# A change to a kernel

A Trainium2 kernel in raw Bass. Each change is traced through the code before it is run; then its result is given, and at the end why.

## The inputs

From the reference program:

~~~python
kernel_name = 'mk_metaformer_d2_conv_nhwc512_r4_b62b75'
~~~

The reference program's inputs, by name, type and shape:

~~~text
x: float32 [2, 16, 64, 128]
L0_conv_pos_bias: float32 [8, 64, 7]
L0_conv_W_qkv: float32 [128, 384]
L0_conv_W_out: float32 [128, 128]
L0_ffn_gate_w: float32 [8, 128]
L0_ffn_gate_b: float32 [8]
L0_ffn_sw1: float32 [2, 512, 128]
L0_ffn_sb1: float32 [2, 512]
L0_ffn_sw2: float32 [2, 128, 512]
L0_ffn_sb2: float32 [2, 128]
L0_ffn_rw1: float32 [8, 512, 128]
L0_ffn_rb1: float32 [8, 512]
L0_ffn_rw2: float32 [8, 128, 512]
L0_ffn_rb2: float32 [8, 128]
L1_conv_mask: float32 [1, 16, 1, 64, 64]
L1_conv_Wq: float32 [128, 128]
L1_conv_bq: float32 [128]
L1_conv_Wk: float32 [128, 128]
L1_conv_bk: float32 [128]
L1_conv_Wv: float32 [128, 128]
L1_conv_bv: float32 [128]
L1_conv_Wp: float32 [128, 128]
L1_conv_bp: float32 [128]
L1_conv_pos_bias: float32 [8, 64, 64]
L1_ffn_gate_w: float32 [8, 128]
L1_ffn_base_w1: float32 [8, 256, 128]
L1_ffn_spline_w1: float32 [8, 256, 128, 8]
L1_ffn_scaler_w1: float32 [8, 256, 128]
L1_ffn_base_w2: float32 [8, 256, 128]
L1_ffn_spline_w2: float32 [8, 256, 128, 8]
L1_ffn_scaler_w2: float32 [8, 256, 128]
L1_ffn_base_w3: float32 [8, 128, 256]
L1_ffn_spline_w3: float32 [8, 128, 256, 8]
L1_ffn_scaler_w3: float32 [8, 128, 256]
~~~

## The kernel

This version passes the check below. Parts that the changes do not touch are left out, as marked.

~~~python
from contextlib import ExitStack
import concourse.bass as bass
import numpy as np
from concourse import mybir
F32 = mybir.dt.float32
U32 = mybir.dt.uint32
F32R = mybir.dt.float32r
I32 = mybir.dt.int32
ACT = mybir.ActivationFunctionType
ALU = mybir.AluOpType
X = mybir.AxisListType.X
P = 128
TOKENS = 2048
TILES = TOKENS // P
GROUP = 4
TURNS = TILES // GROUP
HEADS = 8
DK = 16
PAIRS = HEADS // 2
BLK = 64
# ... lines 21 to 23 left out
EXPERTS = 8
SHARED = 2
FF0 = 512
CH0 = FF0 // P
ROW0 = 2 * FF0 + CH0
FF1 = 256
CH1 = FF1 // P
BASES = 8
# ... lines 32 to 37 left out
SCAL1 = SCAL12 + CH1 * P
CHOICES = 2
SLOT_TILES = CHOICES * TOKENS // P + EXPERTS - 1
SPARE = P
PAIRED = CHOICES * TILES
# ... lines 43 to 60 left out
    def __init__(self, sem, per_turn, credit=0):
        self.sem, self.per_turn, self.credit = sem, per_turn, credit
# ... lines 63 to 67 left out
    def __init__(self, sem, times=1, unroll=2, before=2):
        self.sem, self.times, self.unroll = sem, times, unroll
# ... lines 70 to 72 left out
    def wait(self, eng, turn, n, part=None):
# ... lines 74 to 76 left out
    def __init__(self, eng, sem, turn=0, per_turn=0, done=0):
        self.eng, self.sem, self.turn, self.per_turn, self.done = eng, sem, turn, per_turn, done
# ... lines 79 to 82 left out
def layer_norm_stats(sb, sem, tag, x_sb, eps, stats=None, arrivals=None):
    taken = stats is not None
    if not taken:
        stats = sb(f"{tag}_stats", [P, TILES, 6])
# ... lines 87 to 110 left out
def attention(nc, sem, tag, x_sb, consts, load, arrived, keys, bias_of, fill, w, eps, next_stats,
              x_stats=None, x_arrivals=None):
    V_BUFFERS = 8
# ... lines 114 to 116 left out
    with ExitStack() as own:
        def sb(name, shape, dt=F32):
            return own.enter_context(nc.sbuf_tensor(f"{tag}_{name}", shape, dt))
        def two(name, shape):
            return [sb(f"{name}{i}", shape) for i in range(2)]
        def ps(name, shape):
            return own.enter_context(nc.psum_tensor(f"{tag}_{name}", shape, F32))
        moments, rstd, stats_vector, stats_scalar = layer_norm_stats(sb, sem, "ln", x_sb, eps, x_stats, x_arrivals)
        xn = two("xn", [P, P])
# ... lines 126 to 168 left out
        added = sem("added")
        measured = sem("measured")
# ... lines 171 to 181 left out
        with nc.Block() as block:
# ... lines 183 to 186 left out
            def _(eng):
# ... lines 188 to 203 left out
                def score(n):
# ... lines 205 to 207 left out
                    for b in range(2):
                        for hp in range(PAIRS):
                            rows = slice(2 * DK * hp, 2 * DK * (hp + 1))
                            mm = eng.matmul(ps_S[:, hp, 0, b * BLK:(b + 1) * BLK],
# ... lines 212 to 215 left out
                def turn_probs(n):
                    after(eng, norm_p, n)
                    after(eng, probsT_ok, n - 1)
                    for hp in range(PAIRS):
                        mm = eng.transpose(ps_P[:, hp, :], weights[n % 2][:, 2 * hp:2 * hp + 2, :], ident)
                    mm.then_inc(probs_turned, 1)
                @stage
                def mix(n):
# ... lines 224 to 228 left out
                    for hp in range(PAIRS):
                        cols = slice(2 * DK * hp, 2 * DK * (hp + 1))
                        for b in range(2):
                            rows = slice(b * BLK, (b + 1) * BLK)
                            for r in range(2):
                                mm = eng.matmul(ps_Z[cols, b, 0, 0:BLK], v[n % V_BUFFERS][rows, r, cols],
# ... lines 235 to 249 left out
            def _(eng):
# ... lines 251 to 265 left out
                def scale_q(n):
                    after(eng, proj, n)
                    after(eng, scored, n - 2)
                    for r in range(2):
                        q = ps_qkv[:, 0, :].rearrange("p (b i) -> p b i", b=2)
                        if bq is not None:
                            ins = eng.activation(q_heads[n % 2][:, :, r, :], q, ACT.Identity, scale=q_scale[:, r:r + 1],
                                                 bias=q_bias[:, r:r + 1])
                        else:
                            ins = eng.activation(q_heads[n % 2][:, :, r, :], q, ACT.Copy, scale=q_scale[:, r:r + 1])
# ... lines 276 to 285 left out
                def copy_v(n):
# ... lines 287 to 290 left out
                    for r in range(2):
                        heads = "p (h r c) -> p h r c"
                        ins = eng.activation(v[n % V_BUFFERS][:, r, :].rearrange(heads, r=2, c=DK)[:, :, r, :],
# ... lines 294 to 314 left out
            def _(eng):
# ... lines 316 to 333 left out
                def add_bp(n):
                    after(eng, normed, n)
                    eng.sem_inc(gate, 1)
                    eng.tensor_tensor(x_sb[:, n, :], x_sb[:, n, :], bp, ALU.add).then_inc(based, 1)
# ... lines 338 to 343 left out
            def _(eng):
# ... lines 345 to 350 left out
                eng.tensor_scalar(q_scale[:, :], half, DK ** -0.5, None, ALU.mult).then_inc(ready, 1)
# ... lines 352 to 384 left out
                def add_out(n):
# ... lines 386 to 388 left out
                    eng.tensor_tensor(x_sb[:, n, :], x_sb[:, n, :], ps_out, ALU.add).then_inc(added, 1)
                @stage
                def measure(n):
                    after(eng, added, n)
                    eng.sem_inc(gate, 1)
                    eng.bn_stats(next_stats[:, n, :], x_sb[:, n, :]).then_inc(measured, 1)
                for i in range(TILES + LAST):
# ... lines 396 to 399 left out
                    measure(i - 7)
                    invert_sums(i - 4)
                    add_bias(i - 2)
                eng.wait_ge(measured, TILES)
def rank_experts(eng, chain, sb, scores, earlier, tag):
# ... lines 405 to 413 left out
    chain.after(eng.tensor_tensor(level[:, :, :, :], level[:, :, :, :], first, ALU.mult))
    chain.after(eng.tensor_tensor(above[:, :, :, :], above[:, :, :, :], level[:, :, :, :], ALU.add))
    chain.after(eng.tensor_reduce(rank[:, :, :], above[:, :, :, :], X, ALU.add))
# ... lines 417 to 468 stand in the diff
    best = sb(f"{tag}_best", [P, CHOICES, TILES])
    level = sb(f"{tag}_level", wide)
    first = sb(f"{tag}_first", [P, TILES])
    others = sb(f"{tag}_others", wide)
    order = smaller_first.unsqueeze(1).to_broadcast(wide)
    for k in range(CHOICES):
        if k == 1:
            chain.after(eng.scalar_tensor_tensor(others[:, :, :], choice[:, 0, :, :], far, scores, ALU.mult, ALU.add))
# ... lines 477 to 479 left out
        chain.after(eng.tensor_tensor(level[:, :, :], level[:, :, :], order, ALU.mult))
# ... lines 481 to 484 left out
def gelu_experts(nc, ctx, x_sb, consts, d, splines, wt, gate, b2, pos1, mask1, s_w, s_small, lane_hot, window_bias,
                 normed_dram, routed_dram, to_clear, stats):
    ident = consts[:, C_ID:C_ID + P]
    with ExitStack() as own:
        def sb(name, shape, dt=F32):
            return own.enter_context(nc.sbuf_tensor(f"f0_{name}", shape, dt))
        def ps(name, shape):
            return own.enter_context(nc.psum_tensor(f"f0_{name}", shape, F32))
        def sem(name):
            return ctx.enter_context(nc.semaphore(f"f0_{name}"))
        ALL = EXPERTS + SHARED
        X_BUFFERS = 6
# ... lines 497 to 499 left out
        moments, rstd, stats_vector, stats_scalar = layer_norm_stats(sb, sem, "ln", x_sb, 1e-5, stats)
        xn = sb("xn", [P, TILES, P])
        nT = sb("nT", [P, TILES, P])
# ... lines 503 to 509 stand in the diff
        goes_on = sb("goes_on", [P, EXPERTS, TILES])
        picked = sb("picked", [P, CHOICES, TILES, EXPERTS])
        base = sb("base", wide)
# ... lines 513 to 516 left out
        before = sb("before", [P, EXPERTS, EXPERTS])
# ... lines 518 to 521 left out
        slot = sb("slot", [P, CHOICES, TILES])
        slot_i = sb("slot_i", [P, CHOICES, TILES], I32)
        lane = sb("lane", [P, CHOICES, TILES])
        begins = sb("begins", [P, CHOICES, TILES])
        in_tile = sb("in_tile", [P, CHOICES, TILES, SLOT_TILES + 1])
        entry = sb("entry", [P, CHOICES, TILES, SLOT_TILES + 1], F32R)
        empty = sb("empty", [P, SLOT_TILES])
        rows = sb("rows", [P, CHOICES, TILES], U32)
        tokens = sb("tokens", [P, SLOT_TILES], U32)
# ... lines 531 to 536 stand in the diff
        ps_dn = [ps(f"ps_dn{i}", [P, GROUP, P]) for i in range(3)]
        ps_t = ps("ps_t", [P, GROUP, P])
        ps_lists = ps("ps_lists", [P, GROUP * P])
        ps_g, ps_before, ps_total = (ps_lists[:, i * P:(i + 1) * P].rearrange("p (t e) -> p t e", e=EXPERTS)
                                     for i in range(3))
        ps_slots = ps_lists[:, 3 * P:3 * P + SLOT_TILES + 1]
        turning = [ps_t, ps_dn[0]]
        ps_xT = [ps_t[:, 0, :], ps_lists[:, 0:P]]
        ps_h = [p[:, :].rearrange("p (a b) -> p a b", a=CH0) for p in ps_up[0:2]]
        ps_y = [ps_dn[i][:, 0, :] for i in range(2)]
        STEPS = SHARED * TURNS
# ... lines 548 to 557 left out
        mixT_out = sem("mixT_out")
# ... lines 559 to 562 left out
        up = sem("up")
        acted = sem("acted")
        down = sem("down")
        added = sem("added")
# ... lines 567 to 572 stand in the diff
        h_summed = sem("h_summed")
        h_ok = sem("h_ok")
        y_summed = sem("y_summed")
        y_ok = sem("y_ok")
# ... lines 577 to 585 stand in the diff
                for s in to_clear:
                    eng.sem_clear(s)
                eng.wait_ge(normed, TILES)
                eng.dma_start(normed_dram[0:TOKENS, :].rearrange("(t p) c -> p t c", p=P), xn[:, :, :]).then_inc(kept, 16)
                eng.dma_start(normed_dram[TOKENS:, :], xn[:, 0, :]).then_inc(kept, 16)
                def lot(n):
                    return eng.value_load(lots[0:1, n:n + 1], min_val=SHARED, max_val=ALL - 1)
                def fetch(n):
# ... lines 594 to 597 left out
                    if n < W_BUFFERS:
                        eng.dma_start(wr[b][:, :], d["experts0"][bass.ds(now, 1), :, :]).then_inc(in_w[b], 16)
                        return
                    eng.wait_ge(y_summed, n - W_BUFFERS + 1)
                    with eng.If(now != lot(n - W_BUFFERS)):
                        eng.dma_start(wr[b][:, :], d["experts0"][bass.ds(now, 1), :, :]).then_inc(in_w[b], 16)
                    with eng.Else():
                        eng.sem_inc(in_w[b], 16)
                def store(n):
                    if n >= 0:
                        eng.wait_ge(y_ok, n + 1)
# ... lines 609 to 627 stand in the diff
                for g in range(TURNS + 1):
                    if g >= 1:
                        eng.wait_ge(turned_out, g)
                    if g < TURNS:
                        for t in range(GROUP):
                            eng.wait_ge(normed, g * GROUP + t + 1)
                            mm = eng.transpose(turning[g % 2][:, t, :], xn[:, g * GROUP + t, :], ident)
                        mm.then_inc(turned, 1)
                    if g >= 1:
                        for t in range((g - 1) * GROUP, g * GROUP):
                            mm = eng.matmul(ps_g[:, t, :], nT[:, t, :], gate[:, 0:EXPERTS], start=True, stop=True)
                mm.then_inc(gated, 1)
                def go_up(s):
                    a, g = divmod(s, TURNS)
                    eng.wait_ge(s_w[a], 16)
                    for c in range(CH0):
                        i = s * CH0 + c
                        if i >= 3:
                            eng.wait_ge(acted, i + 1 - 3)
                        eng.matmul(ps_up[i % 3][:, :], wt[a][:, c * P:(c + 1) * P],
                                   nT[:, g * GROUP:(g + 1) * GROUP, :], start=True, stop=True).then_inc(up, 1)
                def go_down(s):
                    a, g = divmod(s, TURNS)
# ... lines 651 to 661 stand in the diff
                    if g >= 1:
                        eng.wait_ge(mixT_out, g)
# ... lines 664 to 677 stand in the diff
                    eng.matmul(ps_total, consts[:, C_ONES:C_ONES + P], chosen[:, :, :], start=True, stop=True)\
                       .then_inc(counted, 1)
                def list_slots():
                    for i in range(PAIRED):
                        k, t = divmod(i, TILES)
                        eng.wait_ge(hot, i + 1)
                        mm = eng.matmul(ps_slots, lane_hot[:, k, t, :], entry[:, k, t, :],
                                        start=(i == 0), stop=(i == PAIRED - 1))
                    mm.then_inc(listed, 1)
                for s in range(TURNS):
# ... lines 688 to 692 left out
                go_down(TURNS - 1)
                list_slots()
                def turn_x(n):
                    if n < SLOT_TILES:
                        eng.wait_ge(in_x[n % X_BUFFERS], 16 * (n // X_BUFFERS + 1))
                        if n >= 2:
                            eng.wait_ge(x_copied, n - 1)
                        eng.transpose(ps_xT[n % 2], slot_x[n % X_BUFFERS][:, :], ident).then_inc(x_turned, 1)
                def slot_up(n):
                    if n < SLOT_TILES:
# ... lines 703 to 707 left out
                        for c in range(CH0):
                            mm = eng.matmul(ps_h[n % 2][:, c, :], wr[b][:, c * P:(c + 1) * P], slot_xT[n % 2][:, :],
                                            start=True, stop=True)
                        mm.then_inc(h_summed, 1)
                def slot_down(n):
                    if n >= 0:
# ... lines 714 to 716 left out
                        for c in range(CH0):
                            mm = eng.matmul(ps_y[n % 2], slot_h[n % 2][:, c, :],
                                            wr[n % W_BUFFERS][:, FF0 + c * P:FF0 + (c + 1) * P],
                                            start=(c == 0), stop=(c == CH0 - 1))
                        mm.then_inc(y_summed, 1)
                eng.wait_ge(acted, TURNS * CH0)
                for n in range(2):
                    turn_x(n)
                eng.wait_ge(added, TURNS)
                for n in range(SLOT_TILES + 1):
                    slot_up(n)
                    turn_x(n + 2)
                    slot_down(n - 1)
                eng.wait_ge(h_ok, SLOT_TILES)
# ... lines 731 to 743 stand in the diff
                for g in range(TURNS):
                    eng.wait_ge(turned, g + 1)
                    eng.activation(nT[:, g * GROUP:(g + 1) * GROUP, :], turning[g % 2][:, :, :], ACT.Copy)\
# ... lines 747 to 750 left out
                def gelus(s):
                    a = s // TURNS
                    if s >= 2:
                        eng.wait_ge(down, s - 1)
                    for c in range(CH0):
                        i = s * CH0 + c
# ... lines 757 to 759 left out
                def copy_mix(g):
                    eng.wait_ge(mixT_mm, g + 1)
                    eng.activation(mixT[:, g * GROUP:(g + 1) * GROUP, :], ps_t[0:ALL, :, :], ACT.Copy)\
                       .then_inc(mixT_out, 1)
                for s in range(TURNS):
                    gelus(s)
                def copy_x(n):
                    if n < SLOT_TILES:
                        eng.wait_ge(x_turned, n + 1)
# ... lines 769 to 771 left out
                def slot_gelu(n):
                    if n < SLOT_TILES:
                        b = n % W_BUFFERS
                        eng.wait_ge(h_summed, n + 1)
                        if n >= 2:
                            eng.wait_ge(y_summed, n - 1)
                        for c in range(CH0):
                            ins = eng.activation(slot_h[n % 2][:, c, :], ps_h[n % 2][:, c, :], ACT.Gelu,
                                                 bias=wr[b][:, 2 * FF0 + c:2 * FF0 + c + 1])
                        ins.then_inc(h_ok, 1)
                def copy_y(n):
                    if n >= 0:
                        b = n % Y_BUFFERS
                        eng.wait_ge(y_summed, n + 1)
# ... lines 786 to 788 left out
                for n in range(2):
                    copy_x(n)
                for n in range(SLOT_TILES + 1):
# ... lines 792 to 802 stand in the diff
                    if n < SLOT_TILES:
                        if n >= X_BUFFERS:
                            eng.wait_ge(x_turned, n - X_BUFFERS + 1)
                        eng.sem_inc(gate_sem, 1)
                        eng.indirect_dma_start(out=slot_x[n % X_BUFFERS][:, :], out_offset=None, in_=normed_dram,
# ... lines 808 to 827 stand in the diff
                    gather_back(m)
            @block.vector
            def _(eng):
# ... lines 831 to 835 left out
                eng.tensor_scalar(smaller_first[:, :], starts[:, 0:EXPERTS], -1.0, float(EXPERTS * P), ALU.mult, ALU.add)
                stats_vector(eng)
                for t in range(TILES):
                    eng.tensor_scalar(xn[:, t, :], x_sb[:, t, :], moments[:, t, 0:1], rstd[:, t:t + 1],
                                      ALU.subtract, ALU.mult).then_inc(normed, 1)
                splines.prepare(eng, 0)
# ... lines 842 to 852 left out
                choice, weight = top_two(eng, chain, sb, probs[:, :, :], -4.0, smaller_first[:, :], "route")
                eng.tensor_tensor(chosen[:, :, :], choice[:, 0, :, :], choice[:, 1, :, :], ALU.add).then_inc(chosen_ok, 1)
                def add_shared(s):
                    eng.wait_ge(down, s + 1)
                    if s >= 1:
                        eng.wait_ge(added, s)
                    g = s % TURNS
                    at = slice(g * GROUP, (g + 1) * GROUP)
                    eng.tensor_tensor(x_sb[:, at, :], x_sb[:, at, :], ps_dn[s % 3][:, :, :], ALU.add)\
                       .then_inc(added, 1)
# ... lines 863 to 910 left out
                chain.after(eng.tensor_scalar(empty[:, :], found, 0.0, consts[:, C_SPARE:C_END], ALU.is_equal, ALU.mult))
                eng.scalar_tensor_tensor(tokens[:, :], found, -1.0, empty[:, :], ALU.add, ALU.add).then_inc(tokens_ok, 1)
                for s in range(1, TURNS):
                    add_shared(s)
                eng.tensor_copy(rows[:, :, :], slot[:, :, :]).then_inc(tokens_ok, 1)
                eng.tensor_tensor(mix[:, :, SHARED:], chosen[:, :, :], probs[:, :, :], ALU.mult).then_inc(mixed, 1)
                for e in range(1, 4):
                    splines.prepare(eng, e)
                shape = [P, PAIRS, 2, BLK]
                for n in range(WINDOWS // 2):
                    ins = eng.tensor_tensor(window_bias[:, n, :, :].rearrange("p (h b) k -> p h b k", b=2),
# ... lines 922 to 947 stand in the diff
        eng.matmul(ps_idle[:, :], consts[:, C_ID:C_ID + P], consts[:, 0:GROUP * P], start=True, stop=True)
def route(nc, ctx, x_sb, consts, d, normed_dram, out, slots, lots, stats):
    ident = consts[:, C_ID:C_ID + P]
    with ExitStack() as own:
        def sb(name, shape, dt=F32):
            return own.enter_context(nc.sbuf_tensor(f"rt_{name}", shape, dt))
        def ps(name, shape):
            return own.enter_context(nc.psum_tensor(f"rt_{name}", shape, F32))
        def sem(name):
            return ctx.enter_context(nc.semaphore(f"rt_{name}"))
        moments, rstd, stats_vector, stats_scalar = layer_norm_stats(sb, sem, "ln", x_sb, 1e-5, stats)
        wide = [P, TILES, EXPERTS]
        xn = sb("xn", [P, TILES, P])
# ... lines 961 to 964 left out
        choice = [sb(f"choice{k}", wide) for k in range(CHOICES)]
# ... lines 966 to 972 left out
        before = sb("before", [P, EXPERTS, EXPERTS])
# ... lines 974 to 1003 left out
        stored = sem("stored")
        s_chain = sem("chain")
        with nc.Block() as block:
            @block.sync
            def _(eng):
                eng.dma_start(gate[:, :], d["gate1"]).then_inc(s_gate, 16)
                eng.dma_start(out[0:TOKENS, :].rearrange("(t p) c -> p t c", p=P), x_sb[:, :, :]).then_inc(stored, 16)
                eng.dma_start(out[TOKENS:, :], x_sb[:, 0, :]).then_inc(stored, 16)
                eng.wait_ge(normed, TILES)
                eng.dma_start(normed_dram[0:TOKENS, :].rearrange("(t p) c -> p t c", p=P), xn[:, :, :])\
                   .then_inc(stored, 16)
                eng.dma_start(normed_dram[TOKENS:, :], xn[:, 0, :]).then_inc(stored, 16)
                eng.wait_ge(stored, 4 * 16)
            @block.tensor
            def _(eng):
                keep_busy(eng, ps_idle, consts, 2)
                eng.wait_ge(s_gate, 16)
                for g in range(TURNS + 1):
                    if g >= 1:
                        eng.wait_ge(turned_out, g)
                    if g < TURNS:
                        for t in range(GROUP):
                            eng.wait_ge(normed, g * GROUP + t + 1)
                            mm = eng.transpose(ps_t[:, t, :], xn[:, g * GROUP + t, :], ident)
                        mm.then_inc(turned, 1)
                    if g >= 1:
                        for t in range((g - 1) * GROUP, g * GROUP):
                            mm = eng.matmul(ps_g[:, t, :], nT[:, t, :], gate[:, :], start=True, stop=True)
                mm.then_inc(gated, 1)
# ... lines 1033 to 1039 left out
                for i in range(PAIRED):
                    k, t = divmod(i, TILES)
                    eng.wait_ge(hot, i + 1)
                    mm = eng.matmul(ps_slots[:, :, :], lane_hot[:, k, t, :], entry[:, k, t, :, :],
# ... lines 1044 to 1055 left out
            def _(eng):
# ... lines 1057 to 1135 left out
                weight = slots[:, :, 1].bitcast(F32)
# ... lines 1137 to 1149 left out
def spline_experts(nc, ctx, consts, ident, normed_dram, out, d, splines, slots, lots):
    with ExitStack() as own:
        def sb(name, shape, dt=F32):
            return own.enter_context(nc.sbuf_tensor(f"kan_{name}", shape, dt))
        def ps(name, shape):
            return own.enter_context(nc.psum_tensor(f"kan_{name}", shape, F32))
        def sem(name):
            return ctx.enter_context(nc.semaphore(f"kan_{name}"))
# ... lines 1158 to 1164 left out
        slot_x = [sb(f"slot_x{i}", [P, P]) for i in range(2)]
# ... lines 1166 to 1194 left out
        in_x, in_12, in_3 = pair("in_x"), pair("in_12", 2), pair("in_3", 2)
# ... lines 1196 to 1206 left out
        FIRST = 2
# ... lines 1208 to 1221 left out
        with nc.Block() as block:
            @block.sync
            def _(eng):
                base = d["experts1"].rearrange("e p r -> (e p) r")
                def fetch_weights(turn, n, prepared, buffer, table, base_buffer, base_table, arrived):
# ... lines 1227 to 1238 left out
                    with eng.Else():
                        eng.sem_inc(arrived.of(n), arrived.each)
                def fetch12(turn, n):
                    if exists(turn, n):
                        px.used.wait(eng, turn, n - 2)
                        eng.sem_inc(gate, 1)
                        at = BASES * 2 * FF1
                        fetch_weights(turn, n, lambda rows: rows, w12[n % 2][:, 0:at], splines.w12_dram,
                                      w12[n % 2][:, at:], lambda rows: rows[:, at:W12], in_12)
                def fetch3(turn, n):
                    if exists(turn, n):
                        ph.used.wait(eng, turn, n - 2)
                        eng.sem_inc(gate, 1)
                        w = w3[n % 2][:, :].rearrange("p (k c) -> p k c", k=CH1)
                        at = BASES * P
# ... lines 1254 to 1260 stand in the diff
                fetch12(0, 1)
                fetch3(0, 0)
                fetch3(0, 1)
# ... lines 1264 to 1269 left out
            def _(eng):
                for c in (px.turned, px.used, ph.used):
                    c.give_credit(eng)
                def turn_x(turn, n):
                    if exists(turn, n):
                        in_x.wait(eng, turn, n)
                        px.copied.wait(eng, turn, n - 2)
                        eng.transpose(ps_x[n % 2][:, :], slot_x[n % 2][:, :], ident).then_inc(px.turned.sem, 1)
                def layers12(turn, n):
                    if exists(turn, n):
# ... lines 1280 to 1283 left out
                        for m in range(2 * CH1):
                            for c in range(FEAT):
                                rhs = px.f[n % 2][:, c, :] if c < BASES else px.s[n % 2][:, :]
                                at = 2 * c * FF1 + m * P
                                mm = eng.matmul(ps_h[n % 2][:, m, :], w12[n % 2][:, at:at + P], rhs,
                                                start=(c == 0), stop=(c == BASES))
                        mm.then_inc(px.used.sem, 1)
                def layer3(turn, n):
                    if exists(turn, n):
# ... lines 1293 to 1296 left out
                        for i in range(CH1 * FEAT):
# ... lines 1298 to 1300 left out
                            mm = eng.matmul(ps_y[n % 2][:, :], lhs, w3[n % 2][:, i * P:(i + 1) * P],
                                            start=(i == 0), stop=(i == CH1 * FEAT - 1))
                        mm.then_inc(ph.used.sem, 1)
# ... lines 1304 to 1317 left out
            def _(eng):
# ... lines 1319 to 1323 left out
                def spread(part, turn, n):
                    part.copied.wait(eng, turn, n)
                    part.ready.wait(eng, turn, n - 2)
                    for j in range(FOLDS):
                        ins = eng.activation(part.t[n % 2][:, j, :], part.u[n % 2][:, :], ACT.Abs,
                                             bias=biases[:, j:j + 1], scale=KNOTS_PER_UNIT)
                    ins.then_inc(part.spread.sem, 1)
# ... lines 1331 to 1364 left out
                def store(turn, n):
                    if exists(turn, n):
                        ph.used.wait(eng, turn, n)
                        out_y.wait(eng, turn, n - 2)
                        slots_ok.wait(eng, turn, n)
                        eng.activation(y_sb[n % 2][:, :], ps_y[n % 2][:, :], ACT.Copy, scale=slots_y[n % 2][:, 1:2].bitcast(F32))\
                           .then_inc(y_ok.sem, 1)
# ... lines 1372 to 1393 left out
            def _(eng):
# ... lines 1395 to 1404 left out
                def bases(part, turn, n):
# ... lines 1406 to 1414 left out
                    for j in range(FOLDS):
                        ins = eng.scalar_tensor_tensor(part.f[n % 2][:, j, :], part.u[n % 2][:, :],
# ... lines 1417 to 1446 left out
            def _(eng):
                for c in (tokens_ok, slots_ok, out_y):
                    c.give_credit(eng)
                def gather_x(turn, n):
                    if exists(turn, n):
# ... lines 1452 to 1457 left out
                        eng.indirect_dma_start(out=slot_x[n % 2][:, :], out_offset=None, in_=normed_dram,
                                               in_offset=bass.IndirectOffsetOnAxis(ap=tokens_x[n % 2][:, 0:1], axis=0))\
                           .then_inc(in_x.of(n), 16)
# ... lines 1461 to 1464 left out
                def landed_y(turn, n):
                    if exists(turn, n):
                        scattered.wait(eng, turn, n)
                        eng.sem_inc(out_y.sem, 1)
                def scatter_y(turn, n):
                    if exists(turn, n):
                        y_ok.wait(eng, turn, n)
                        slots_ok.wait(eng, turn, n)
                        eng.sem_inc(gate, 1)
# ... lines 1474 to 1489 left out
def build(nc, d, out, stop=9):
    with ExitStack() as ctx:
        def sb(name, shape, dt=F32):
            return ctx.enter_context(nc.sbuf_tensor(name, shape, dt))
        def sem(name):
            return ctx.enter_context(nc.semaphore(name))
        x_sb = sb("x_sb", [P, TILES, P])
        consts = sb("consts", [P, C_END])
        ident = consts[:, C_ID:C_ID + P]
        stats = sb("stats", [P, TILES, 6])
        w0_sb = sb("w0_sb", [P, 4 * P])
        s_x = [sem(f"s_x{g}") for g in range(TURNS)]
# ... lines 1502 to 1511 left out
        routed_dram = nc.dram_tensor("routed_dram", (SLOT_TILES * P, P), F32).ap()
        with nc.sbuf_tensor("lane_hot", [P, CHOICES, TILES, P], F32R) as lane_hot:
# ... lines 1514 to 1518 left out
        splines = SplineWeights(lambda name, shape: prepared.enter_context(nc.sbuf_tensor(f"sw_{name}", shape, F32)),
                                lambda name: sem(f"sw_{name}"), d, w12_dram, w3_dram)
        with ExitStack() as early:
            def early_sb(name, shape):
                return early.enter_context(nc.sbuf_tensor(name, shape, F32))
            wt = [early_sb(f"wt{i}", [P, ROW0]) for i in range(SHARED)]
            gate0 = early_sb("gate0", [P, 2 * EXPERTS])
            b2 = early_sb("b2", [EXPERTS + SHARED, P])
# ... lines 1527 to 1530 left out
            with ExitStack() as own:
# ... lines 1532 to 1534 left out
                def load0(eng):
                    for g in range(TURNS):
                        at = slice(g * GROUP, (g + 1) * GROUP)
                        eng.dma_start(x_sb[:, at, :], d["x"].rearrange("(t p) c -> p t c", p=P)[:, at, :])\
# ... lines 1539 to 1542 left out
                    eng.dma_start(pads0[:, :, :], d["pads0"]).then_inc(s_w0, 16)
                    eng.dma_start(gate0[:, :], d["gate0"]).then_inc(s_small, 16)
                    eng.dma_start(b2[:, :], d["b2"]).then_inc(s_small, 16)
                    eng.dma_start(pos1[:, :, :], d["pos1"]).then_inc(s_small, 16)
# ... lines 1547 to 1553 stand in the diff
                    eng.wait_ge(s_w0, 48)
                def fill0(eng, logits):
                    for lg in logits:
                        eng.tensor_copy(lg[:, :, BLK:BLK + 2 * NEIGH], pads0[:, :, :]).then_inc(filled, 1)
                    eng.wait_ge(filled, len(logits))
                attention(nc, attention_sem, "a0", x_sb, consts, load0, arrived0, BLK + 2 * NEIGH,
                          lambda n: bias0[:, :, :], fill0,
                          {n: w0_sb[:, i * P:(i + 1) * P] for i, n in enumerate(("wq", "wk", "wv", "wo"))}, 1e-6, stats,
                          x_arrivals=s_x)
            gelu_experts(nc, ctx, x_sb, consts, d, splines, wt, gate0, b2, pos1, mask1, s_w, s_small, lane_hot, window_bias,
                         normed_dram, routed_dram, attention_sems.values(), stats)
        with ExitStack() as own:
            w1_sb = own.enter_context(nc.sbuf_tensor("w1_sb", [P, 4 * P + 2], F32))
            bp_row = own.enter_context(nc.sbuf_tensor("bp_row", [P, P], F32))
            bv_col = own.enter_context(nc.sbuf_tensor("bv_col", [P, 1], F32))
            s_w1 = sem("s_w1")
            def load1(eng):
# ... lines 1571 to 1576 stand in the diff
                pass
            w = {n: w1_sb[:, i * P:(i + 1) * P] for i, n in enumerate(("wq", "wk", "wv", "wo"))}
            w |= {"bq": w1_sb[:, 4 * P:4 * P + 1], "bk": w1_sb[:, 4 * P + 1:4 * P + 2],
                  "bv": bv_col[:, :], "bp": bp_row[:, :]}
            attention(nc, attention_sem, "a1", x_sb, consts, load1, arrived1, BLK,
                      lambda n: window_bias[:, n % (WINDOWS // 2), :, :],
                      fill1, w, 1e-6, stats, stats)
        prepared.close()
        route(nc, ctx, x_sb, consts, d, normed_dram, out, slots, lots, stats)
        spline_experts(nc, ctx, consts, ident, normed_dram, out, d, splines, slots, lots)
# ... lines 1587 to 1652 left out
~~~

## The check

Each version is built for the chip and then run in the instruction-level simulator with its race detector on. The run must end, and the outputs must be finite and agree with the reference within bounds. A version can fail by a data race, a semaphore race, a deadlock, NaN or inf, wrong values, a read of memory that it has not written, or a refusal by the build. The simulator fills memory that was never written with NaN and refuses most reads of bytes that still belong to an earlier tile.

## Change 1, to the kernel above

~~~diff
--- before.py
+++ after.py
@@ -417,52 +417,53 @@
     return rank
 class SplineWeights:
     FIRST = BASES * 2 * FF1
+    BUFFERS = 3
     def __init__(self, sb, sem, d, w12_dram, w3_dram):
         self.d, self.w12_dram, self.w3_dram = d, w12_dram, w3_dram
-        self.raw = [sb(f"raw{i}", [P, self.FIRST + CH1 * BASES * P]) for i in range(2)]
-        self.scal = [sb(f"scal{i}", [P, SCAL1]) for i in range(2)]
-        self.loaded = [sem(f"loaded{i}") for i in range(2)]
-        self.stored = [sem(f"stored{i}") for i in range(2)]
-        self.scaled = [sem(f"scaled{i}") for i in range(2)]
-        self.folded = [sem(f"folded{i}") for i in range(2)]
+        self.raw = [sb(f"raw{i}", [P, self.FIRST + CH1 * BASES * P]) for i in range(self.BUFFERS)]
+        self.scal = [sb(f"scal{i}", [P, SCAL1]) for i in range(self.BUFFERS)]
+        self.loaded = [sem(f"loaded{i}") for i in range(self.BUFFERS)]
+        self.stored = [sem(f"stored{i}") for i in range(self.BUFFERS)]
+        self.scaled = [sem(f"scaled{i}") for i in range(self.BUFFERS)]
+        self.folded = [sem(f"folded{i}") for i in range(self.BUFFERS)]
     def load(self, eng, e):
-        a = e % 2
-        if e >= 2:
-            eng.wait_ge(self.stored[a], 32 * (e // 2))
+        a = e % self.BUFFERS
+        if e >= self.BUFFERS:
+            eng.wait_ge(self.stored[a], 32 * (e // self.BUFFERS))
         eng.dma_start(self.raw[a][:, 0:self.FIRST], self.d["experts1"][e, :, 0:self.FIRST]).then_inc(self.loaded[a], 16)
         eng.dma_start(self.raw[a][:, self.FIRST:].rearrange("p (k c) -> p k c", k=CH1),
                       self.d["experts1"][e, :, W12:].rearrange("p (k c) -> p k c", k=CH1)[:, :, 0:BASES * P])\
            .then_inc(self.loaded[a], 16)
         eng.dma_start(self.scal[a][:, :], self.d["scalers1"][e, :, :]).then_inc(self.loaded[a], 16)
     def views(self, e):
-        raw, scal = self.raw[e % 2], self.scal[e % 2]
+        raw, scal = self.raw[e % self.BUFFERS], self.scal[e % self.BUFFERS]
         return (raw[:, 0:self.FIRST].rearrange("p (c o) -> p c o", c=BASES), scal[:, 0:SCAL12],
                 raw[:, self.FIRST:].rearrange("p (k c o) -> p k c o", k=CH1, c=BASES),
                 scal[:, SCAL12:].rearrange("p (k o) -> p k o", k=CH1))
     def prepare(self, eng, e):
-        a = e % 2
+        a = e % self.BUFFERS
         first, scal12, last, scal3 = self.views(e)
-        eng.wait_ge(self.loaded[a], 48 * (e // 2 + 1))
+        eng.wait_ge(self.loaded[a], 48 * (e // self.BUFFERS + 1))
         eng.tensor_tensor(first, first, scal12.unsqueeze(1).to_broadcast([P, BASES, 2 * FF1]), ALU.mult)\
            .then_inc(self.scaled[a], 1)
         eng.tensor_tensor(last, last, scal3.unsqueeze(2).to_broadcast([P, CH1, BASES, P]), ALU.mult)\
            .then_inc(self.scaled[a], 1)
-        eng.wait_ge(self.scaled[a], 2 * (e // 2) + 1)
+        eng.wait_ge(self.scaled[a], 2 * (e // self.BUFFERS) + 1)
         eng.tensor_tensor(first[:, 0:FOLDS, :], first[:, 0:FOLDS, :], first[:, FOLDS:, :], ALU.subtract)\
            .then_inc(self.folded[a], 1)
-        eng.wait_ge(self.scaled[a], 2 * (e // 2) + 2)
+        eng.wait_ge(self.scaled[a], 2 * (e // self.BUFFERS) + 2)
         for k in range(CH1):
             eng.tensor_tensor(last[:, k, 0:FOLDS, :], last[:, k, 0:FOLDS, :], last[:, k, FOLDS:, :],
                               ALU.subtract).then_inc(self.folded[a], 1)
     def store(self, eng, e):
-        a = e % 2
-        eng.wait_ge(self.folded[a], (1 + CH1) * (e // 2 + 1))
+        a = e % self.BUFFERS
+        eng.wait_ge(self.folded[a], (1 + CH1) * (e // self.BUFFERS + 1))
         rows = slice(e * P, (e + 1) * P)
         eng.dma_start(self.w12_dram[rows, :], self.raw[a][:, 0:self.FIRST]).then_inc(self.stored[a], 16)
         eng.dma_start(self.w3_dram[rows, :], self.raw[a][:, self.FIRST:]).then_inc(self.stored[a], 16)
     def all_stored(self, eng):
-        for a in range(2):
-            eng.wait_ge(self.stored[a], 32 * (EXPERTS // 2))
+        for a in range(self.BUFFERS):
+            eng.wait_ge(self.stored[a], 32 * len(range(a, EXPERTS, self.BUFFERS)))
 def top_two(eng, chain, sb, scores, far, smaller_first, tag):
     wide = [P, TILES, EXPERTS]
     choice = sb(f"{tag}_choice", [P, CHOICES, TILES, EXPERTS])
@@ -503,7 +504,7 @@
         probs = sb("probs", wide)
         top = sb("top", [P, TILES])
         mix = sb("mix", [P, TILES, ALL])
-        mixT = sb("mixT", [ALL, TILES, P])
+        mixT = xn[0:ALL, :, :]
         hid = [sb(f"hid{i}", [P, CH0, GROUP * P]) for i in range(2)]
         chosen = sb("chosen", wide)
         smaller_first = sb("smaller_first", [P, EXPERTS])
@@ -531,6 +532,8 @@
         slot_x = [sb(f"slot_x{i}", [P, P]) for i in range(X_BUFFERS)]
         slot_xT = [sb(f"slot_xT{i}", [P, P]) for i in range(2)]
         wr = [sb(f"wr{i}", [P, ROW0]) for i in range(W_BUFFERS)]
+        back = [wr[m // (ROW0 // P)][:, m % (ROW0 // P) * P:(m % (ROW0 // P) + 1) * P] for m in range(PAIRED)]
+        BACK = 8
         slot_h = [sb(f"slot_h{i}", [P, CH0, P]) for i in range(2)]
         slot_y = [sb(f"slot_y{i}", [P, P]) for i in range(Y_BUFFERS)]
         ps_up = [ps(f"ps_up{i}", [P, GROUP * P]) for i in range(3)]
@@ -567,6 +570,7 @@
         kept = sem("kept")
         in_x = [sem(f"in_x{i}") for i in range(X_BUFFERS)]
         in_w = [sem(f"in_w{i}") for i in range(W_BUFFERS)]
+        in_back = [sem(f"in_back{i}") for i in range(PAIRED // BACK)]
         out_y = [sem(f"out_y{i}") for i in range(Y_BUFFERS)]
         x_turned = sem("x_turned")
         x_copied = sem("x_copied")
@@ -577,9 +581,8 @@
         measured = sem("measured")
         s_chain = sem("chain")
         gate_sem = sem("gate")
-        arrivals = [len(range(b, SLOT_TILES, X_BUFFERS)) for b in range(X_BUFFERS)]
-        STORE = {4: 1, 9: 2, 18: 3, 24: 4, 34: 5}
-        LOAD = {9: 3, 14: 4, 23: 5, 29: 6, 38: 7}
+        STORE = {5: 1, 10: 2, 15: 3, 20: 4, 25: 5, 33: 6}
+        LOAD = {10: 4, 15: 5, 20: 6, 25: 7}
         with nc.Block() as block:
             @block.sync
             def _(eng):
@@ -609,19 +612,14 @@
                         eng.dma_start(routed_dram[n * P:(n + 1) * P, :], slot_y[n % Y_BUFFERS][:, :])\
                            .then_inc(out_y[n % Y_BUFFERS], 16)
                 splines.store(eng, 0)
-                splines.load(eng, 2)
+                splines.load(eng, 3)
                 eng.wait_ge(lots_ok, 1)
                 for n in range(W_BUFFERS):
                     fetch(n)
                 for n in range(SLOT_TILES):
                     fetch(n + W_BUFFERS)
                     store(n)
-                    if n in LOAD:
-                        splines.load(eng, LOAD[n])
-                    if n in STORE:
-                        splines.store(eng, STORE[n])
-                for e in (6, 7):
-                    splines.store(eng, e)
+                splines.store(eng, EXPERTS - 1)
             @block.tensor
             def _(eng):
                 eng.wait_ge(s_small, 64)
@@ -651,11 +649,16 @@
                     eng.wait_ge(acted, (s + 1) * CH0)
                     if s >= 3:
                         eng.wait_ge(added, s - 2)
+                    if a == 1:
+                        eng.wait_ge(mixT_out, g + 1)
                     for t in range(GROUP):
                         for c in range(CH0):
                             mm = eng.matmul(ps_dn[s % 3][:, t, :], hid[s % 2][:, c, t * P:(t + 1) * P],
                                             wt[a][:, FF0 + c * P:FF0 + (c + 1) * P],
-                                            start=(c == 0), stop=(c == CH0 - 1))
+                                            start=(c == 0), stop=(c == CH0 - 1 and a == 0))
+                        if a == 1:
+                            mm = eng.matmul(ps_dn[s % 3][:, t, :], mixT[:, g * GROUP + t, :], b2[:, :],
+                                            start=False, stop=True)
                     mm.then_inc(down, 1)
                 def turn_mix(g):
                     eng.wait_ge(mixed, 1)
@@ -664,14 +667,6 @@
                     for t in range(GROUP):
                         mm = eng.transpose(ps_t[0:ALL, t, :], mix[:, g * GROUP + t, :], ident)
                     mm.then_inc(mixT_mm, 1)
-                def output_biases(g):
-                    s = STEPS + g
-                    eng.wait_ge(mixT_out, g + 1)
-                    eng.wait_ge(added, s - 2)
-                    for t in range(GROUP):
-                        mm = eng.matmul(ps_dn[s % 3][:, t, :], mixT[:, g * GROUP + t, :], b2[:, :],
-                                        start=True, stop=True)
-                    mm.then_inc(down, 1)
                 def count():
                     eng.wait_ge(chosen_ok, 1)
                     eng.matmul(ps_before, consts[:, C_UPPER:C_UPPER + P], chosen[:, :, :], start=True, stop=True)
@@ -731,13 +726,11 @@
                 for s in range(TURNS, STEPS + 1):
                     if s < STEPS:
                         go_up(s)
+                        turn_mix(s - TURNS)
                     if s == TURNS:
                         eng.wait_ge(y_ok, SLOT_TILES)
                     else:
                         go_down(s - 1)
-                        turn_mix(s - 1 - TURNS)
-                for g in range(TURNS):
-                    output_biases(g)
             @block.scalar
             def _(eng):
                 stats_scalar(eng)
@@ -792,11 +785,13 @@
                     slot_gelu(n)
                     copy_x(n + 2)
                     copy_y(n - 1)
+                    if n in STORE:
+                        splines.store(eng, STORE[n])
+                    if n in LOAD:
+                        splines.load(eng, LOAD[n])
                 for s in range(TURNS, STEPS):
                     gelus(s)
-                    if s >= TURNS + 1:
-                        copy_mix(s - 1 - TURNS)
-                copy_mix(TURNS - 1)
+                    copy_mix(s - TURNS)
             @block.gpsimd
             def _(eng):
                 def gather(n):
@@ -808,20 +803,16 @@
                                                in_offset=bass.IndirectOffsetOnAxis(ap=tokens[:, n:n + 1], axis=0))\
                            .then_inc(in_x[n % X_BUFFERS], 16)
                 def gather_back(m):
-                    b = m % X_BUFFERS
                     t, k = divmod(m, CHOICES)
-                    if m >= X_BUFFERS:
-                        eng.wait_ge(measured, m - X_BUFFERS + 1)
-                    eng.sem_inc(gate_sem, 1)
-                    eng.indirect_dma_start(out=slot_x[b][:, :], out_offset=None, in_=routed_dram,
+                    eng.indirect_dma_start(out=back[m], out_offset=None, in_=routed_dram,
                                            in_offset=bass.IndirectOffsetOnAxis(ap=rows[:, k, t:t + 1], axis=0))\
-                       .then_inc(in_x[b], 16)
+                       .then_inc(in_back[m // BACK], 16)
                 eng.wait_ge(kept, 32)
                 eng.wait_ge(tokens_ok, 1)
                 for n in range(SLOT_TILES):
                     gather(n)
                 eng.wait_ge(tokens_ok, 2)
-                eng.wait_ge(x_turned, SLOT_TILES)
+                eng.wait_ge(y_summed, SLOT_TILES)
                 for b in range(Y_BUFFERS):
                     eng.wait_ge(out_y[b], 16 * len(range(b, SLOT_TILES, Y_BUFFERS)))
                 for m in range(PAIRED):
@@ -922,26 +913,27 @@
                                             pos1[:, :, :].unsqueeze(2).to_broadcast(shape),
                                             mask1[:, 2 * n:2 * n + 2, :].unsqueeze(1).to_broadcast(shape), ALU.add)
                 chain.after(ins)
-                for e in range(4, 7):
+                for e in range(4, EXPERTS):
                     splines.prepare(eng, e)
-                for s in range(TURNS, TURNS + 2):
-                    add_shared(s)
-                splines.prepare(eng, 7)
-                for s in range(TURNS + 2, STEPS + TURNS):
-                    add_shared(s)
-                eng.wait_ge(added, STEPS + TURNS)
-                for t in range(TILES):
-                    xt = x_sb[:, t, :]
-                    for k in range(CHOICES):
-                        m = CHOICES * t + k
-                        b = m % X_BUFFERS
-                        eng.wait_ge(in_x[b], 16 * (arrivals[b] + m // X_BUFFERS + 1))
+                def add_routed(j):
+                    eng.wait_ge(in_back[j], 16 * BACK)
+                    for m in range(j * BACK, (j + 1) * BACK):
+                        t, k = divmod(m, CHOICES)
                         if k >= 1:
                             eng.wait_ge(measured, m)
-                        eng.scalar_tensor_tensor(xt, slot_x[b][:, :], weight[:, k, t:t + 1], xt, ALU.mult, ALU.add)\
+                        xt = x_sb[:, t, :]
+                        eng.scalar_tensor_tensor(xt, back[m], weight[:, k, t:t + 1], xt, ALU.mult, ALU.add)\
                            .then_inc(measured, 1)
-                    eng.wait_ge(measured, CHOICES * (t + 1))
-                    ins = eng.bn_stats(stats[:, t, :], x_sb[:, t, :])
+                def measure(g):
+                    eng.wait_ge(measured, CHOICES * GROUP * (g + 1))
+                    for t in range(g * GROUP, (g + 1) * GROUP):
+                        ins = eng.bn_stats(stats[:, t, :], x_sb[:, t, :])
+                    return ins
+                for g in range(TURNS):
+                    add_shared(TURNS + g)
+                    eng.wait_ge(added, TURNS + g + 1)
+                    add_routed(g)
+                    ins = measure(g)
                 chain.after(ins)
 def keep_busy(eng, ps_idle, consts, times):
     for _ in range(times):
@@ -1254,7 +1246,6 @@
                         fetch_weights(turn, n, lambda rows: rows.rearrange("p (k c) -> p k c", k=CH1), w[:, :, 0:at],
                                       splines.w3_dram, w[:, :, at:],
                                       lambda rows: rows[:, W12:].rearrange("p (k c) -> p k c", k=CH1)[:, :, at:], in_3)
-                splines.all_stored(eng)
                 in_x.wait(eng, 0, 0)
                 in_x.wait(eng, 0, 1)
                 fetch12(0, 0)
@@ -1547,7 +1538,7 @@
                     eng.dma_start(mask1[:, :, :], d["mask1"]).then_inc(s_small, 16)
                     for i in range(SHARED):
                         eng.dma_start(wt[i][:, :], d["experts0"][i, :, :]).then_inc(s_w[i], 16)
-                    for e in range(2):
+                    for e in range(SplineWeights.BUFFERS):
                         splines.load(eng, e)
                 def arrived0(eng):
                     eng.wait_ge(s_c, 16)
@@ -1571,6 +1562,7 @@
                 eng.dma_start(w1_sb[:, :], d["w1"]).then_inc(s_w1, 16)
                 eng.dma_start(bp_row[:, :], d["rows1"][:, P:]).then_inc(s_w1, 16)
                 eng.dma_start(bv_col[:, :], d["rows1"][0:1, 0:P].rearrange("o p -> p o")).then_inc(s_w1, 16)
+                splines.all_stored(eng)
             def arrived1(eng):
                 eng.wait_ge(s_w1, 48)
             def fill1(eng, logits):
~~~

### Trace

1. Hunks in order.
 - `SplineWeights`: two buffers become `BUFFERS = 3`; touches `raw`, `scal`, `loaded`, `stored`, `scaled`, `folded` and every count.
 - `mixT` becomes `xn[0:ALL, :, :]`.
 - `back` is 32 views of `wr`; `in_back` is four semaphores.
 - `arrivals` goes; `STORE` and `LOAD` are renumbered.
 - Sync: loads 3, keeps stores 0 and 7; the rest move to the scalar loop.
 - `go_down`: for `a == 1` a bias matmul joins each PSUM group; `output_biases` goes.
 - `turn_mix` runs one step earlier; `copy_mix(s - TURNS)` follows.
 - Gpsimd: `gather_back` writes `back[m]`, without throttle or `gate_sem`; it waits for `y_summed`.
 - Vector tail: prepares 4 to 7, then add, route and measure per group.
 - `all_stored` moves to `load1`; `load0` loads three experts.

2. Spline counts. Buffer 0 holds experts 0, 3, 6; buffer 1 holds 1, 4, 7; buffer 2 holds 2, 5. `load(3)` waits `stored[0]` at 32, `load(6)` at 64, `load(7)` waits `stored[1]` at 64. `prepare(7)` waits `loaded[1]` at 48*3 = 144, `scaled[1]` at 5 and 6. `store(7)` waits `folded[1]` at 9. `all_stored` waits 96, 96, 64. Each matches the increments made. Could a later DMA fill an earlier count? Each next load of a buffer is issued after the full store count, and each store after `folded`, so only one expert is in flight per buffer.

3. Are `scal` and `raw` free at reload? Store waits for `folded`, whose instructions wait for both `scaled` increments, so the multiplies are complete; reload waits for the stores' full 32.

4. Does the new scalar order hang? Loop n runs 0 to 39. n=5: store 1 needs `prepare(1)`, which comes after `add_shared(1..3)`; those need `down` 4, from `go_down(TURNS - 1)` before the slot loop. n=10: store 2, then load 4 (needs store 1, issued at n=5). n=15: store 3 (load 3 came from sync), then load 5. n=20: store 4, load 6. n=25: store 5, load 7. n=33: store 6. Vector `prepare(4)` needs load 4, and `store(3)` needs `prepare(3)`, which precedes `prepare(4)`. No vector step between needs a later slot trip. All eight experts are loaded and stored once. Sync's last store waits only on `prepare(7)`, supplied by n=25. No cycle.

5. `mixT` on top of `xn`. Readers of `xn` are the early transposes and the two `kept` DMAs, which cover all partitions. First new writer: `copy_mix(0)`, on scalar after the slot loop. Is the DMA read ordered before it? Gpsimd has `eng.wait_ge(kept, 32)` before any gather; tensor waits `in_x`, transposes, and scalar waits `x_turned`. 32 is the full count for two DMAs. The transposes precede `turned`, waited by scalar. `mixT` is written before `go_down` reads it: `eng.wait_ge(mixT_out, g + 1)`. Shape [10, 16, 128] from partition 0 equals the old tile.

6. PSUM `ps_t`. `turn_mix(0)` now precedes the `y_ok` wait. Could scalar still read `ps_xT[0]`, the same bank? Last even slot is 38; `copy_x(38)` runs in trip 36 and `slot_gelu(38)` in trip 38 on the same in-order queue, and tensor waits `h_ok` at `SLOT_TILES` first. `y_ok` protects `ps_dn[0:2]`, and `go_down(4)` still comes after it. For g ≥ 1, `turn_mix` waits `mixT_out` at g. The bank is never read and written at once.

7. Tensor and scalar handshake. s=4: `go_up(4)`, `turn_mix(0)`, `y_ok`. s=5: `go_up(5)` i=23 waits `acted` 21; scalar does `gelus(4)`, `copy_mix(0)` (mixT_mm 1 given), then `gelus(5)`, whose `down` need is 4, already there. `turn_mix(1)` waits `mixT_out` 1. `go_down(4)` waits acted 20, added 2, mixT_out 1. s=6: `gelus(6)` needs `down` 5, from `go_down(4)` before `go_up(6)`. s=7: `gelus(7)` needs 6, from `go_down(5)`. s=8: `go_down(7)` waits mixT_out 4 (from `copy_mix(3)`) and added 5 (`add_shared(4)`). Closed. `added` 5 comes while vector then waits `in_back[0]`; `added` 6 is needed by no tensor step, so a slow gather stops nothing here.

8. Accumulation. For each t, c=0 has start and clears the bank's bits, then c=1..3 and the bias matmul with `start=False` add on the same 128 columns. The Trainium skill's PSUM page says a clear touches bits, not data, so t=1 leaves finished t=0 sums in place; groups are not interleaved. The bias operands have K=10 at partition 0, M=128, N=128, fp32. With `a == 0`, stop stays at c=3. The removed `output_biases` added the same product once per tile, so values agree apart from rounding order.

9. `back` in `wr`. ROW0 = 1024+4 = 1028, and 1028 // 128 = 8, so m=0..31 maps to `wr[0..3]`, columns 0..1023. Four buffers are needed; `W_BUFFERS` is defined in a line left out. Matmuls read these columns; `y_summed` at 39 is after the last `slot_down`, and MATMULs complete in order. Scalar's GELU bias lies at 1024..1027, disjoint. Fetches into `wr` finish before the slot matmuls that use them, through `in_w` in lines left out. `rows` is ready through `tokens_ok` 2, `routed_dram` through the `out_y` waits, which stay. The dropped `x_turned` wait guarded `slot_x`, no longer written here. The dropped `measured` wait guarded reuse, and no `back` view is reused. The dropped `gate_sem` increment carried no wait of its own.

10. `in_back[j]` gets exactly eight DMAs of 16, and vector waits 128, so partial completions cannot satisfy it. Group j covers m=8j..8j+7, tiles 4j..4j+3, the same tiles as `add_shared(4+j)`, whose completion is awaited by `added` 5+j. For k=1 `measured` ≥ m covers the k=0 add of the same tile; `measure(g)` waits 8(g+1). g=3: 32. Only the last `bn_stats` is chained; vector completes in order.

11. `all_stored` now sits in attention 1's load. Readers of `w12_dram` come in a later block, and `raw` is closed after that attention, so the wait comes earlier than both uses. It cannot hang: all stores are issued in the previous block.

12. Space. Added: 6144*4 = 24576 B for `raw`, plus 4*SCAL1 for `scal`, whose term `SCAL12` is in lines left out; removed: 16*128*4 = 8192 B. The total cannot be formed, since `WINDOWS`, `W_BUFFERS` and other tiles are left out. Eight more semaphores likewise.

13. Weighing: every traced order closes. The riskiest new access is the gather into `wr`, closed by `eng.wait_ge(y_summed, SLOT_TILES)`; next is `mixT` over `xn`, closed by `eng.wait_ge(kept, 32)`. What remains is the unseen space sum and `W_BUFFERS`. The forecast is a pass.

Verdict before the run: it passes the check (chance of passing: 77 in 100).

### Result

The version passed the check. It also gave the right result on a Trainium2 chip.

## Why change 1 passed

A near version failed with a data race:

~~~text
RaceCondition: Single-core race (core 0)
WRITE(rt_gate) without proper synchronization with prior op READ(sw_raw0) that updates sw_stored0 to 96, but this WRITE only waited on sw_stored0 >= 64. Both are SDMA packets (numbered per (queue, engine) ring, over the whole run, in the order their producers registered them): prior is packets on HWDGE queue of Activation (qActDynamicHW) engines 0,1,2,3,4,5,6,7,8,9,10,11,12,13,14,15 (#23 on engine 0); current is packets on HWDGE queue of SP (qSPDynamicHW) engines 0,1,2,3,4,5,6,7,8,9,10,11,12,13,14,15 (#94 on engine 0): different DMA queues, and nothing but a waited semaphore orders packets acr [cut]
[cut]
~~~

From that version to this one (the hunks that bear on the fault; 10 others are left out):

~~~diff
--- before.py
+++ after.py
@@ -1252,5 +1247,4 @@
                                       splines.w3_dram, w[:, :, at:],
                                       lambda rows: rows[:, W12:].rearrange("p (k c) -> p k c", k=CH1)[:, :, at:], in_3)
-                splines.all_stored(eng)
                 in_x.wait(eng, 0, 0)
                 in_x.wait(eng, 0, 1)
@@ -1569,4 +1563,5 @@
                 eng.dma_start(bp_row[:, :], d["rows1"][:, P:]).then_inc(s_w1, 16)
                 eng.dma_start(bv_col[:, :], d["rows1"][0:1, 0:P].rearrange("o p -> p o")).then_inc(s_w1, 16)
+                splines.all_stored(eng)
             def arrived1(eng):
                 eng.wait_ge(s_w1, 48)
~~~

The easiest place to break was the reuse of `raw` after `prepared.close()`. This change moves most `splines.store` calls into the scalar loop, so expert 6, the third tenant of buffer 0, is stored from the Activation queue at trip 33. The line that keeps it right is `splines.all_stored(eng)` at the end of `load1`. It waits for 96, 96 and 64 before `route` can write into freed bytes.

The near version kept `all_stored` in `spline_experts`, after `route`. Its message names `WRITE(rt_gate)` from the SP queue against `READ(sw_raw0)`, which takes `sw_stored0` to 96. Only 64 had been waited for, likely the wait in `splines.load(eng, 6)`, whose count is 32 * 2. `prepared.close()` lets `rt_gate` share those bytes.

The kernel before the change also had the late `all_stored`. There every store and the `gate` load were issued from `sync`, so likely one queue protected them. The deciding rule is in the message: between different DMA queues "nothing but a waited semaphore orders packets". The Trainium skill's DMA page agrees that completion semaphores are the ordering an author has. The near version on a chip: not run.

The trace in hindsight. The forecast was right. Step 11 decided it: `all_stored` runs before `raw` is closed and handed on. It named no new tenant, and step 13 ranked `wr` and `mixT` as riskier; the near run shows that the `raw` handover was the fragile one.

Recounted: 96, 96, 64; 144; 9; eight DMAs of 16 for 128; 39 slots; 1028 // 128 = 8; 24576 B and 8192 B; eight new semaphores.

Steps 9 and 12 rested on left-out lines, for `W_BUFFERS`, the `in_w` waits and the space total. Step 11 did not say that the engine running `load1` is left out. The pass settles the space and `W_BUFFERS` doubts.

To carry over. When DMA reads of a buffer move to another issuing queue, find the next tensor placed on its bytes after the scope closes, and check that a wait for the full final store count precedes that tensor's first write.
